# A change to a kernel

A Trainium2 kernel in raw Bass. Each change is traced through the code before it is run; then its result is given, and at the end why.

## The inputs

The reference program's inputs, by name, type and shape:

~~~text
L0_attn_x: float32 [2, 1024, 256]
L0_attn_Wq: float32 [256, 256]
L0_attn_Wk: float32 [256, 256]
L0_attn_Wv: float32 [256, 256]
L0_attn_Wo: float32 [256, 256]
L0_ffn_w_gate_up: float32 [2048, 256]
L0_ffn_w_down: float32 [256, 1024]
L1_attn_Wq: float32 [2048, 256]
L1_attn_Wk: float32 [512, 256]
L1_attn_Wv: float32 [512, 256]
L1_attn_Wo: float32 [256, 2048]
L1_attn_Wkc: float32 [32, 128]
L1_attn_Wgslc: float32 [16, 256]
L1_attn_Wgswa: float32 [16, 256]
L1_ffn_w_gate: float32 [1024, 256]
L1_ffn_w_up: float32 [1024, 256]
L1_ffn_w_down: float32 [256, 1024]
L2_attn_W_in: float32 [256, 4640]
L2_attn_b_in: float32 [4640]
L2_attn_conv_w: float32 [2560, 4]
L2_attn_conv_b: float32 [2560]
L2_attn_A_log: float32 [32]
L2_attn_D_param: float32 [32]
L2_attn_dt_bias: float32 [32]
L2_attn_norm_w: float32 [2048]
L2_attn_W_out: float32 [2048, 256]
L2_attn_b_out: float32 [256]
L2_attn_mup_vector: float32 [4640]
L2_ffn_w1: float32 [704, 256]
L2_ffn_w2: float32 [704, 256]
L2_ffn_w3: float32 [256, 704]
L3_attn_Ws: float32 [256, 32]
L3_attn_Wa: float32 [256, 32]
L3_attn_Wo: float32 [256, 256]
L3_attn_bo: float32 [256]
L3_ffn_router_w: float32 [256, 16]
L3_ffn_W1: float32 [16, 256, 512]
L3_ffn_W2: float32 [16, 512, 256]
~~~

## The kernel

This version passes the check below. Parts that the changes do not touch are left out, as marked.

~~~python
import numpy as np
from contextlib import ExitStack
import concourse.bass as bass
from concourse import mybir
F32 = mybir.dt.float32
U32 = mybir.dt.uint32
I32 = mybir.dt.int32
F32R = mybir.dt.float32r
ALU = mybir.AluOpType
ACT = mybir.ActivationFunctionType
AX = mybir.AxisListType
T = 2048
NT = 16
D = 256
NEG = -1.0e30
X0, XNT0, CONST0, WA0, WF0, WK0, EX0, END = 0, 4096, 8192, 9216, 22224, 28672, 52000, 53200
# ... lines 17 to 20 left out
    def __init__(self, sem, base):
        self.sem, self.base = sem, base
class Waits:
    def __init__(self, engine):
        self.engine, self.had = engine, {}
    def wait_ge(self, signal, n):
        n = n + signal.base if n > 0 else 0
        if n > self.had.get(signal.sem.name, 0):
            self.had[signal.sem.name] = n
            self.engine.wait_ge(signal.sem, n)
class Slots:
    def __init__(self, n):
        self.n, self.at, self.freed = n, -1, [None] * n
    def take(self, name, count):
        self.at = (self.at + 1) % self.n
        before, self.freed[self.at] = self.freed[self.at], (name, count)
        return self.at, before
class Order:
    def __init__(self):
        self.steps, self.count, self.no = [], {}, {}
    def add(self, *step):
        n = self.count.get(step[0], 0)
        self.count[step[0]] = n + 1
        self.no[step] = n
        self.steps.append(step)
class Tally:
    def __init__(self):
        self.n, self.at = 0, {}
    def add(self, *key):
        self.n += 1
        self.at[key] = self.n
class Net:
    def __init__(self, nc, ctx, ins, outs):
        self.nc, self.ctx, self.ins, self.outs = nc, ctx, ins, outs
# ... lines 55 to 59 left out
        self.rounded = ctx.enter_context(nc.sbuf_tensor("rounded", [128, END - R0], F32R))
# ... lines 61 to 66 left out
        self.X = self.sb(X0, 16, 256)
        self.XNT = self.sb(XNT0, 2, 2048)
# ... lines 69 to 74 left out
    def flag(self, name, total):
        if name not in self.sems:
            self.sems[name] = self.ctx.enter_context(self.nc.semaphore(name))
            self.made[name] = 0
        base = self.made[name]
        self.made[name] += total
        return Signal(self.sems[name], base)
# ... lines 82 to 90 left out
    def sbr(self, at, *shape):
        return self.view(self.rounded, at - R0, shape)
    def sbw(self, at, *shape):
        return self.view(self.whole, at, shape)
    def sb(self, at, *shape):
        if at >= R0:
            return self.view(self.back, at - R0, shape)
        return self.view(self.front, at, shape)
# ... lines 99 to 109 left out
class Barrier(Stage):
    def __init__(self, net):
        self.all = net.flag("all_done", 4)
# ... lines 113 to 126 left out
class Begin(Stage):
    def __init__(self, net):
        self.net = net
        self.blank = net.flag("blank", 2)
        self.const = net.flag("consts", 2)
# ... lines 132 to 148 left out
class Input(Stage):
    def __init__(self, net, arrived, groups):
        self.net, self.arrived, self.groups = net, arrived, groups
# ... lines 152 to 155 left out
class Load(Stage):
    def __init__(self, net, name, pairs, more=0):
        self.net, self.pairs, self.after = net, pairs, []
        self.total = 16 * (len(pairs) + more)
        self.arrived = net.flag(name, self.total)
    def sp(self, e, w):
        for signal, n in self.after:
            w.wait_ge(signal, n)
        for dst, src in self.pairs:
            e.dma_start(dst, self.net.ins[src]).then_inc(self.arrived.sem, 16)
class Norm(Stage):
    def __init__(self, net, XN=None, work=WK0, x=None, inside=False, last=6):
        self.net, self.XN, self.x, self.inside, self.last = net, XN, x, inside, last
        self.st = net.sb(work, 16, 6)
        self.mv = net.sb(work + 96, 16, 2)
        self.sd = net.sb(work + 128, 16)
        self.tmp = [net.sb(work + 256 + 256 * i, 256) for i in range(8)] if XN is None else None
        self.stat = net.flag("n_stat", 16)
        self.mean = net.flag("n_mean", 16)
        self.add = net.flag("n_eps", 4 if inside else 0)
        self.root = net.flag("n_root", 4)
        self.inv = net.flag("n_inv", 0 if inside else 4)
        self.xn = net.flag("n_xn", 16)
        self.turned = net.flag("n_turned", 16)
        self.out = net.flag("n_out", 4)
# ... lines 181 to 183 left out
        at = (self.last if g == 3 else 6) if self.inside else 2 * (g % 2)
# ... lines 185 to 203 left out
    def dve_stats(self, e, w, g):
        X, four = self.net.X, slice(4 * g, 4 * g + 4)
# ... lines 206 to 215 left out
    def dve_rows(self, e, w, g):
# ... lines 217 to 222 left out
        for i in range(4 * g, 4 * g + 4):
            if self.XN is None:
                w.wait_ge(self.turned, i - 7)
            e.tensor_scalar(self.row(i), self.net.X[:, i, :], self.mv[:, i, 0:1], self.sd[:, i:i + 1],
                            ALU.subtract, ALU.mult).then_inc(self.xn.sem, 1)
    def pool_root(self, e, w, g):
        sd = self.sd[:, 4 * g:4 * g + 4]
# ... lines 230 to 257 stand in the diff
        for step in self.order.steps:
            n = self.order.no[step]
            if step[0] == "up":
# ... lines 261 to 268 left out
                for k in range(2):
                    t = e.matmul(PS[:, 2 + n % 2, :], self.Wgu[:, k, 1024 + f * 128:1024 + f * 128 + 128],
                                 XNT[:, k, tok], start=(k == 0), stop=(k == 1))
                t.then_inc(self.u.sem, 1)
                if self.side:
                    self.side.pe_piece(e, w, n)
            elif step[0] == "turn":
# ... lines 276 to 287 stand in the diff
        for step in self.order.steps:
# ... lines 289 to 295 left out
    def dve(self, e, w):
        X, PS = self.net.X, self.net.PS
        for step in self.order.steps:
            n = self.order.no[step]
            if step[0] == "up":
# ... lines 301 to 313 stand in the diff
            elif step[0] == "down":
                _, tt, i = step
                x = X[:, tt * 4 + i:tt * 4 + i + 2, :]
# ... lines 317 to 322 left out
class Zeros0(Stage):
    def __init__(self, net, heads):
        self.net, self.h = net, heads
        self.done = net.flag("z_done", 4)
        self.ks = [net.flag("z_ones%d" % i, 1) for i in range(2)]
        self.qs = [net.flag("z_zeros%d" % i, 1) for i in range(2)]
    def dve(self, e, w):
        e.memset(self.h.KS[:, 0].bitcast(F32), 1.0).then_inc(self.ks[0].sem, 1)
    def zeros(self, e, i):
# ... lines 332 to 335 left out
        net, h = self.net, self.h
# ... lines 337 to 346 left out
class Heads0(Stage):
    def __init__(self, net):
        self.net = net
        sb, sbr = net.sb, net.sbr
        self.W = [[sb(WA0 + 512 * (2 * i + j), 2, 256) for j in range(2)] for i in range(2)]
# ... lines 352 to 358 stand in the diff
        self.ra = [sb(WA0 + 8704 + 512 * i, 512) for i in range(2)]
# ... lines 360 to 371 stand in the diff
        self.PT = [sb(at + 19200 + 2048 * i, 4, 512) for i in range(2)]
        self.wq = Load(net, "w_q", [(self.W[0][0], "l0_wq"), (self.W[0][1], "l0_wqs")])
        self.wk = Load(net, "w_k", [(self.W[1][0], "l0_wk"), (self.W[1][1], "l0_wks")])
        self.wt = Load(net, "w_turn", [(self.Tc, "l0_tc"), (self.Ts, "l0_ts")])
        self.wv = Load(net, "w_values", [(self.Wv, "l0_wv"), (self.Wo, "l0_wo")])
    FIRST, PROJ, TURN, OUT, BEGIN = (-0.05, 0.8), (-0.35, 0.5), 0.25, (0.05, 1.05), 0.2
    LAG = {"pe": {"mt": 0.15, "s2": -0.1, "pv": 0.05},
           "act": {"proj": 0.1, "v": -0.2, "s2": -0.15, "o": -0.05, "at": -0.2},
# ... lines 380 to 387 stand in the diff
                                              for o in self.orders]
        ring = Slots(3)
        self.slot = {}
        for step in p:
            if step[0] in ("v", "at"):
# ... lines 393 to 405 stand in the diff
    def order(self, engine):
        steps, lag = [], self.LAG[engine]
        length = [1 + q for _, _, _, q in self.units]
        begin = [self.BEGIN + sum(length[:u]) for u in range(17)]
        pe, act, dve, pool = (engine == k for k in ("pe", "act", "dve", "pool"))
        def add(t, *step):
            steps.append((t + lag.get(step[0], 0.0), len(steps), step))
        def proj(k, at, reach):
# ... lines 414 to 423 left out
        def first(u, at, reach):
            q = self.units[u][3]
            if u == 0:
                s1 = [(t, 0, h) for h in range(4) for t in range(4)]
            else:
                s1 = [(t, r, h) for t in range(4) for r in range(q + 1) for h in range(4)]
# ... lines 430 to 463 left out
        for b in range(2):
            for i in range(8):
                if pe or act:
                    add(begin[8] + 0.05 * i / 8 if b else -1.4 + 0.05 * i, "v", b, i)
        first(0, -1.0, 0.8)
        for u in range(16):
            second(u)
            if u < 15:
# ... lines 472 to 477 stand in the diff
                if pe or act:
                    add(t, "at", b, i)
# ... lines 480 to 485 stand in the diff
        c = j - 4 * self.units[u][3]
        return None if c < 0 else c * 128
    def begin(self, u, j):
        return self.cut(u, j) or 0
    def take(self, w, key):
        i, before = self.slot[key]
        if before:
            if "a" in before[0]:
                w.wait_ge(self.activations, self.an[before[1]])
            if "d" in before[0]:
                w.wait_ge(self.results, self.dn[before[1]])
        return self.net.PS[:, 5 + i, :]
    def bank(self, key):
        return self.net.PS[:, 5 + self.slot[key][0], :]
    def wait_set(self, w, u, h):
        z = u // 2
        if u == 0:
# ... lines 503 to 512 stand in the diff
        net, PS, XNT, P = self.net, self.net.PS, self.net.XNT, self.products
        for step in self.orders[0]:
# ... lines 515 to 517 left out
            elif kind == "proj":
# ... lines 519 to 521 left out
                if x > 0:
                    w.wait_ge(self.wk.arrived, self.wk.total)
# ... lines 524 to 529 left out
            elif kind == "v":
                _, b, i = step
                w.wait_ge(self.wv.arrived, self.wv.total)
                w.wait_ge(self.norm.out, 4 if b > 0 else i // 4 + 1)
                o = self.take(w, step)
                tok = slice(b * 1024 + i * 128, b * 1024 + i * 128 + 128)
# ... lines 536 to 541 stand in the diff
                nk = 128 * (4 * q + t4 + 1)
                n = min(512, nk - 512 * r)
                s = u // 2 % 2
                qt = slice((4 * q + t4) * 128, (4 * q + t4) * 128 + 128)
                o = self.take(w, step)
# ... lines 547 to 615 left out
    def act(self, e, w):
        PS, A = self.net.PS, self.activations
        for step in self.orders[1]:
# ... lines 619 to 625 left out
            elif kind == "scale":
                w.wait_ge(self.wq.arrived, self.wq.total)
                for i in range(2):
                    e.activation(self.W[0][i], self.W[0][i], ACT.Copy, scale=0.25).then_inc(self.scaled.sem, 1)
# ... lines 630 to 637 stand in the diff
                w.wait_ge(self.products, self.pn[step])
                if b > 0:
                    w.wait_ge(self.products, self.pn[self.last("pv", 7)])
                e.activation(self.V[:, i, 0:272].rearrange("p (h c) -> p h c", h=16)[:, :, 0:16],
                             self.bank(step)[:, 0:256].rearrange("p (h d) -> p h d", h=16), ACT.Copy).then_inc(A.sem, 1)
            elif kind == "mt":
# ... lines 644 to 649 left out
                t.then_inc(A.sem, 1)
# ... lines 651 to 672 left out
    def dve(self, e, w):
        D, X = self.results, self.net.X
        for step in self.orders[2]:
# ... lines 676 to 680 left out
            elif kind == "proj":
                _, k, x, tt, i = step
                o = slice(tt * 512, tt * 512 + 512)
                w.wait_ge(self.wt.arrived, self.wt.total)
                w.wait_ge(self.products, self.pn[step])
                if i == 0:
                    if tt or k:
                        before = (k, x, 0) if tt else (k - 1, x, 1)
                        w.wait_ge(self.pooled, self.gn[("proj", *before)])
                        w.wait_ge(self.activations, self.an[("proj", *before)])
                    e.tensor_tensor(self.ra[x], self.bank(step), self.Tc[:, o], ALU.mult).then_inc(D.sem, 1)
                else:
                    if (k, x, tt) != (0, 0, 0):
# ... lines 694 to 699 stand in the diff
                w.wait_ge(self.products, self.pn[step])
                if u > 1:
                    w.wait_ge(D, self.dn["max", u - 2])
                o, nm = self.bank(step), self.nm[u % 2][:, r, t, h:h + 1]
                if 512 * r + n == 128 * (4 * self.units[u][3] + t + 1):
                    w.wait_ge(self.zeros.done, 1)
                    e.tensor_tensor_reduce(o[:, 0:n], o[:, 0:n], self.causal[:, 512 - n:512], -1.0, 3.0e38, ALU.add, ALU.min,
                                           nm).then_inc(D.sem, 1)
                else:
                    e.tensor_reduce(nm, o[:, 0:n], AX.X, ALU.max, negate=True).then_inc(D.sem, 1)
            elif kind == "less":
                u = step[1]
                nm = self.nm[u % 2]
                w.wait_ge(D, self.dn["s1", u, 3, 1, 3])
                e.tensor_tensor(nm[:, 0], nm[:, 0], nm[:, 1], ALU.min).then_inc(D.sem, 1)
            elif kind == "high":
                u = step[1]
                w.wait_ge(self.zeros.done, 1)
                w.wait_ge(D, self.dn["less", u] if self.units[u][3] else self.dn["s1", u, 3, 0, 3])
# ... lines 719 to 734 left out
            elif kind == "recip":
                u = step[1]
                w.wait_ge(self.products, self.pn["ot", u])
                if u > 0:
                    w.wait_ge(D, self.dn["ot", u - 1])
# ... lines 740 to 751 left out
                                ALU.mult).then_inc(D.sem, 1)
            elif kind == "out":
# ... lines 754 to 759 stand in the diff
        for step in self.orders[3]:
            kind = step[0]
            if kind == "turn":
                _, k, x, tt = step
                w.wait_ge(self.results, self.dn["proj", k, x, tt, 0])
                w.wait_ge(self.results, self.dn["proj", k, x, tt, 1])
# ... lines 766 to 776 stand in the diff
                p = self.PT[j % 2][:, 2 * a:2 * a + 2, c:c + 128]
                w.wait_ge(self.activations, self.an[step])
                e.affine_select(out=p, in_=p, compare_op=ALU.is_ge, fill=0.0, base=0, pattern=[[0, 2], [1, 128]],
                                channel_multiplier=-1).then_inc(G.sem, 1)
# ... lines 781 to 789 stand in the diff
        i = 4 * (z % 2) + h
# ... lines 791 to 794 left out
    def move(self, e, w, z, h, o, signal):
        s = z % 2
        r = 64 if h < 2 else 0
        e.dma_start(self.QS[r:r + 64, s, h, o].bitcast(F32), self.rows(z, h, 0, o)).then_inc(signal.sem, 16)
        for i in (r, r + 32):
            e.dma_start(self.KS[i:i + 32, s, h, o].bitcast(F32), self.rows(z, h, 1, o)).then_inc(signal.sem, 16)
    def sp(self, e, w):
        halves = [slice(0, 512), slice(512, 1024)]
        self.keep(e, w, 0, 0, 0)
# ... lines 804 to 815 stand in the diff
        w.wait_ge(self.zeros.qs[1], 1)
        for h in range(4):
            self.move(e, w, 1, h, slice(0, 1024), self.moved[1][h])
        for z in range(2, 8):
            k, s = z // 2, z % 2
            if s == 0:
                for tt in range(2):
# ... lines 823 to 837 stand in the diff
        sb = net.sb
        self.Wk, self.Wv = sb(WA0, 2, 512), sb(WA0 + 1024, 2, 512)
        self.Tc, self.Ts = sb(WA0 + 2048, 1024), sb(WA0 + 11264, 1024)
        self.Wo = sb(WA0 + 3072, 16, 256)
        self.Wq = sb(WA0 + 7168, 2, 2048)
        self.Wg = sb(WA0 + 12288, 2, 32)
# ... lines 844 to 848 left out
        self.G = sb(WK0 + 13312, 16, 16)
        self.sg = sb(WK0 + 13568, 512)
        work = WK0 + 13568
        self.P = [sb(work + 4096 * i, 4, 1024) for i in range(2)]
        self.PT = [sb(work + 8192 + 512 * i, 512) for i in range(3)]
        self.st = [sb(net.misc + 32 * i, 4, 8) for i in range(2)]
        self.scale = float(np.float32(1.0) / np.sqrt(np.float32(128.0)))
        self.load = Load(net, "w_attn", [(self.Wk, "l1_wk"), (self.Wv, "l1_wv"), (self.Tc, "l1_tc"), (self.Ts, "l1_ts"),
                                         (self.Wg, "l1_wg"), (self.Wq, "l1_wq")])
        self.late = Load(net, "w_attn_out", [(self.Wo, "l1_wo")])
# ... lines 859 to 864 left out
    def plan(self, net, ffn, Wd, before):
        self.ffn, self.Wd, self.before = ffn, Wd, before
        self.units = [(G, qt) for G in range(8) for qt in range(8)]
        p, a, d, g = self.orders = [self.order(k) for k in ("pe", "act", "dve", "pool")]
        self.pn, self.an, self.dn, self.gn = [{s: i + 1 for i, s in enumerate(s for s in o if s[0] not in self.OWN)}
                                              for o in self.orders]
        ring = Slots(3)
        self.slot = {}
        for step in p:
# ... lines 874 to 885 left out
        self.products = net.flag("b_products", len(self.pn))
        self.activations = net.flag("b_activations", len(self.an))
        self.results = net.flag("b_dve_results", len(self.dn))
        self.pooled = net.flag("b_pool_results", len(self.gn))
        self.selected = net.flag("b_gate_first", 1)
    def order(self, engine):
        steps, lag = [], self.LAG[engine]
        pe, act, dve, pool = (engine == k for k in ("pe", "act", "dve", "pool"))
        def add(t, *step):
            steps.append((t + lag.get(step[0], 0.0), len(steps), step))
        def proj(t, *part):
# ... lines 897 to 925 left out
        for n, (G, qt) in enumerate(self.units):
# ... lines 927 to 947 left out
        for G in range(8):
# ... lines 949 to 969 left out
    def bank(self, key):
        return self.net.PS[:, 4 + self.slot[key][0], :]
    def take(self, w, key):
        before = self.slot[key][1]
        if before:
            if before[0] == "a":
                w.wait_ge(self.activations, self.an[before[1]])
            else:
                w.wait_ge(self.results, self.dn[before[1]])
        return self.bank(key)
    def last(self, n):
# ... lines 981 to 989 left out
    def pe(self, e, w):
        net, PS, XNT, P = self.net, self.net.PS, self.net.XNT, self.products
# ... lines 992 to 998 stand in the diff
                f.norm.pe_turn(e, w, 3)
            elif kind == "gate":
                o = self.take(w, step)
# ... lines 1002 to 1013 left out
            elif kind == "v":
# ... lines 1015 to 1021 stand in the diff
                t.then_inc(P.sem, 1)
            elif kind == "proj":
# ... lines 1024 to 1070 left out
    def act(self, e, w):
        PS, A = self.net.PS, self.activations
        for step in self.orders[1]:
# ... lines 1074 to 1109 left out
    def dve(self, e, w):
        X, D = self.net.X, self.results
        for step in self.orders[2]:
# ... lines 1113 to 1177 left out
    def pool(self, e, w):
        S = self.pooled
        for step in self.orders[3]:
# ... lines 1181 to 1202 left out
class Clear(Stage):
    def __init__(self, net):
        self.net = net
        self.zero = net.sb(CONST0 + 784, 128)
        self.spare = net.sb(CONST0 + 912, SLOTS, 2)
        self.blank = net.flag("clear_blank", 3)
        self.done = net.flag("clear_done", 48)
# ... lines 1210 to 1223 left out
        self.net = net
        sb, m = net.sb, net.misc
# ... lines 1226 to 1247 left out
        self.H = [sb(WK0 + 14352 + 64 * i, 64) for i in range(8)]
# ... lines 1249 to 1259 left out
        self.load = Load(net, "w_attn", [(self.Win, "l2_win"), (self.vec, "l2_vec"),
                                         (self.dv, "l2_dt"), (self.bout, "l2_bout")])
        self.late = Load(net, "w_attn_out", [(self.Wout, "l2_wout")])
class MambaSteps:
    def __init__(self, net, mem):
        self.net, self.m = net, mem
        s = net.flag
        self.mm = s("d_mm", 1)
        self.held = s("d_held", 1)
        self.back = s("d_back", 1)
        self.lin = s("d_lin", 4)
        self.exp = s("d_exp", 2)
        self.chain = s("d_chain", 15)
        self.a_in = s("d_a_in", 1)
        self.a = s("d_a", 1)
        self.turned = s("d_turned", 4)
        self.r = s("d_rows", 8)
        self.prod = s("d_products", 17)
        self.high = s("d_high", 4)
        self.W = [net.sb(WA0 + 13376 + 512 * i, 16, 32) for i in range(6)]
        self.wide = net.sb(WA0 + 13376 + 512 * 5, 512)
        self.rows = net.sb(WA0 + 16448, 1024)
    def pe_begin(self, e, w):
        net, m = self.net, self.m
# ... lines 1284 to 1295 left out
        net, j = self.net, n - 14
# ... lines 1297 to 1315 left out
        elif n in (20, 21):
# ... lines 1317 to 1326 left out
        net, m, W, c = self.net, self.m, self.W, self.lin
# ... lines 1328 to 1342 left out
        net, m, W, R, c = self.net, self.m, self.W, self.rows, self.chain
# ... lines 1344 to 1386 left out
        elif n in (22, 23):
# ... lines 1388 to 1400 left out
class MambaScan(Stage):
# ... lines 1402 to 1414 left out
    NORM = {"pe": {"turn": (32.5, 32.6, 33.3, 34.2)}, "act": {"xnt": (32.6, 32.7, 33.4, 34.3)},
# ... lines 1416 to 1418 left out
        self.net, self.m, self.norm, self.clear = net, mem, norm, clear
        conv, half = self.conv, self.half = [], []
# ... lines 1421 to 1429 left out
        beside = [k for kinds in self.NORM.values() for k in kinds]
        self.pn, self.an, self.dn, self.gn = [{s: i + 1 for i, s in enumerate(s for s in o if s[0] not in beside)}
                                              for o in (p, a, d, g)]
        ring_a, ring_b = Slots(2), Slots(3)
        self.slot = {}
        for step in p:
# ... lines 1436 to 1441 left out
        self.products = net.flag("m_products", len(self.pn))
        self.activations = net.flag("m_activations", len(self.an))
        self.results = net.flag("m_dve_results", len(self.dn))
# ... lines 1445 to 1447 left out
    A, B, S, Y = (0, 1), (2, 3, 4), 7, (5, 6)
    def order(self, engine):
        at, steps = self.AT[engine], []
        def add(t, *step):
            steps.append((t, len(steps), step))
# ... lines 1453 to 1472 left out
        for kind, places in self.NORM[engine].items():
# ... lines 1474 to 1495 left out
    def take(self, w, key, banks):
        i, before = self.slot[key]
        if before:
            engine, freed = before
            if engine == "a":
                w.wait_ge(self.activations, self.an[freed])
            else:
                w.wait_ge(self.results, self.dn[freed])
        return self.net.PS[:, banks[i], :]
    def bank(self, key, banks):
        return self.net.PS[:, banks[self.slot[key][0]], :]
    def pe(self, e, w):
        net, m, P = self.net, self.m, self.products
        ident, XNT = net.ident, net.XNT
        S = net.PS[:, self.S, :].rearrange("p (c d) -> p c d", c=8)
        for step in self.orders["pe"]:
# ... lines 1512 to 1646 left out
        net, m, A = self.net, self.m, self.activations
        for step in self.orders["act"]:
# ... lines 1649 to 1714 left out
    def dve(self, e, w):
        net, m, D = self.net, self.m, self.results
        S = net.PS[:, self.S, :].rearrange("p (c d) -> p c d", c=8)
        for step in self.orders["dve"]:
# ... lines 1719 to 1805 left out
        net, m, G = self.net, self.m, self.pooled
        e.memset(m.RAW[:, :, 0:3], 0.0).then_inc(self.blank.sem, 1)
        for step in self.orders["pool"]:
# ... lines 1809 to 1877 left out
    def __init__(self, net):
        self.net = net
        self.Q12 = net.sbr(R0 + 16960, 2, 1408)
        self.Q3 = net.sbr(R0 + 22080, 6, 256)
        W12, self.W3 = net.sb(R0 + 12608, 2, 1408), net.sb(R0 + 15424, 6, 256)
        self.W12 = W12
        self.all3 = ((W12[:, :, 0:704], self.Q12[:, :, 0:704]), (W12[:, :, 704:1408], self.Q12[:, :, 704:1408]),
                     (self.W3, self.Q3))
        self.tm = net.sb(WA0 + 9280, 1536)
        self.st = net.sb(WA0 + 10816, 12)
        self.load = Load(net, "w_ffn3", [(W12, "l2_w12"), (self.W3, "l2_w3")])
        self.sum = net.flag("q_sum", 3)
        self.all = net.flag("q_all", 1)
        self.gam = net.flag("q_gamma", 1)
        self.thr = net.flag("q_half", 2)
        self.low = net.flag("q_low", 3)
        self.high = net.flag("q_high", 3)
# ... lines 1895 to 1911 left out
        elif n in (8, 16, 24):
# ... lines 1913 to 1922 left out
        self.net, self.m, self.q, self.steps, self.before = net, mem, q, steps, before
        at = R0 + 256
        self.XP = [net.sbr(at + 2048 * i, 2, 2, 512) for i in range(2)]
        self.H = [net.sbr(at + 4096 + 1024 * i, 2, 512) for i in range(9)]
        self.tmp = [net.sb(at + 13312 + 512 * i, 512) for i in range(3)]
        self.prod = [net.sb(at + 14848 + 512 * i, 512) for i in range(3)]
        order = self.order = Order()
        order.add("split", 0)
        order.add("split", 1)
        for tt in range(5):
# ... lines 1933 to 1954 left out
        PS, q, norm = self.net.PS, self.q, self.before.norm
        for step in self.order.steps:
# ... lines 1957 to 1998 left out
        XNT = self.net.XNT
        for step in self.order.steps:
# ... lines 2001 to 2023 left out
        X, PS = self.net.X, self.net.PS
        for step in self.order.steps:
# ... lines 2026 to 2047 left out
        net = self.net
        for step in self.order.steps:
# ... lines 2050 to 2069 left out
    def __init__(self, net):
        sb = net.sb
        P0 = WA0
        self.Wsa = sb(P0, 2, 64)
        self.Wo = sb(P0 + 128, 2, 256)
        self.bo = sb(P0 + 640, 256)
        self.Wr = sb(P0 + 896, 2, 32)
        self.XN = sb(P0 + 1024, 16, 258)
        self.QT, self.KT = sb(P0 + 5152, 1024), sb(P0 + 6176, 1024)
        self.AW = P0 + 7200
        self.MW = MW = self.AW + 3584
        self.to1 = sb(MW + 4352, 16, 2)
        self.idx = sb(MW + 4384, 2, 16)
        self.tcol = sb(MW + 4416, SLOTS)
        assert MW + 4416 + SLOTS <= EW0
        self.G = [sb(MW + 258 * i, 258) for i in range(3)] + [sb(P0 + 1024 + 258 * i, 258) for i in range(5)]
        self.YT = sb(R0, 2, 16, 256)
        self.load = Load(net, "w_attn", [(self.Wsa, "l3_wsa"), (self.Wo, "l3_wo"), (self.bo, "l3_bo"),
                                         (self.Wr, "l3_wr")])
# ... lines 2089 to 2091 left out
    def __init__(self, net, first, last, signal=None):
        self.net, self.first, self.last = net, first, last
        self.arrived = signal or net.flag("w_experts", 32 * 16)
        self.after = []
# ... lines 2096 to 2103 left out
    def __init__(self, net, first, arrived, router, attend):
        self.net, self.first, self.arrived, self.router, self.attend = net, first, arrived, router, attend
# ... lines 2106 to 2115 left out
    def __init__(self, net, mem):
        self.net, self.m = net, mem
        self.added = net.flag("b_added", 16)
# ... lines 2119 to 2320 left out
class Attend3(Stage):
# ... lines 2322 to 2488 left out
    def dve(self, e, w):
        net, m, PS, X, D = self.net, self.m, self.net.PS, self.net.X, self.results
# ... lines 2491 to 2536 left out
class Experts(Stage):
    def __init__(self, net, mem, router, weights):
        self.net, self.m, self.router, self.weights = net, mem, router, weights
        at = mem.MW
        self.G = mem.G
        self.XT = [net.sbw(at + 776 + 256 * i, 256) for i in range(3)]
        self.HT = [net.sbw(at + 1544 + 512 * i, 512) for i in range(3)]
        self.Wup = [net.sbw(mem.AW - 2048 + 1024 * i, 2, 512) for i in range(3)]
        self.Yb = [net.sb(at + 3584 + 256 * i, 256) for i in range(3)]
        s = net.flag
        N = len(self.G)
        self.xin = [s("rows_dma%d" % i, 16 * len(range(i, SLOTS, N))) for i in range(N)]
        self.out = [s("e_out%d" % i, 16 * len(range(i, SLOTS, 3))) for i in range(3)]
        self.xp, self.xt, self.up, self.si = s("e_x_turned", SLOTS), s("e_xt", SLOTS), s("e_up", SLOTS), s("e_silu", SLOTS)
        self.dn, self.yc, self.wc = s("e_down", SLOTS), s("e_y", SLOTS), s("e_weights", SLOTS)
        self.col = {}
# ... lines 2553 to 2576 left out
    def pe(self, e, w):
        PS, whole, att = self.net.PS, self.net.whole, self.attend
        last = len(att.units) - 1
# ... lines 2580 to 2598 left out
    def act(self, e, w):
        PS = self.net.PS
        for n in range(-1, SLOTS + 1):
# ... lines 2602 to 2607 left out
            if s >= 0:
                w.wait_ge(self.dn, s + 1)
                w.wait_ge(self.out[s % 3], 16 * (s // 3))
                e.activation(self.Yb[s % 3], PS[:, 6 + s % 2, 0:256], ACT.Copy,
                             scale=self.g(s)[:, 257:258]).then_inc(self.yc.sem, 1)
# ... lines 2613 to 2647 left out
class Combine(Stage):
    def __init__(self, net, mem, experts):
        self.net, self.m, self.x = net, mem, experts
        self.got = [[net.flag("tile_dma%d" % (2 * g + n), 16) for n in range(2)] for g in range(4)]
        self.first = net.flag("c_first", 4)
        self.second = net.flag("c_second", 4)
        self.stored = net.flag("out", 64)
    def dve(self, e, w):
        X, Y = self.net.X, self.m.YT
        flat = lambda t: t.rearrange("p a b -> p (a b)")
        for g in range(4):
            t = slice(4 * g, 4 * g + 4)
            w.wait_ge(self.got[g][0], 16)
            e.tensor_tensor(flat(X[:, t, :]), flat(X[:, t, :]), flat(Y[:, 0, t, :]), ALU.add).then_inc(self.first.sem, 1)
            w.wait_ge(self.got[g][1], 16)
            w.wait_ge(self.first, g + 1)
            e.tensor_tensor(flat(X[:, t, :]), flat(X[:, t, :]), flat(Y[:, 1, t, :]), ALU.add).then_inc(self.second.sem, 1)
    def sp(self, e, w):
# ... lines 2666 to 2672 left out
        for g in range(4):
            t = slice(4 * g, 4 * g + 4)
            w.wait_ge(self.second, g + 1)
            e.dma_start(self.net.outs["out"][:, t, :], self.net.X[:, t, :]).then_inc(self.stored.sem, 16)
        w.wait_ge(self.stored, 64)
def stages(net):
    out = [Begin(net)]
    x = [net.flag("x_in%d" % g, 16) for g in range(4)]
# ... lines 2681 to 2703 stand in the diff
    scan = MambaScan(net, m, Norm(net, last.XN, CONST0 + 784, inside=True), clear)
    m = last
    weights = LoadExperts(net, 0, 3)
    m.load.after = [(scan.products, len(scan.pn))]
    weights.after = [(scan.activations, len(scan.an)), (scan.results, len(scan.dn)), (scan.pooled, len(scan.gn))]
# ... lines 2709 to 2801 left out
def kernel(**inputs):
# ... lines 2803 to 2807 left out
    ins = {k: nc.dram_tensor(k, v.shape, mybir.dt.from_np(v.dtype), kind="ExternalInput").ap()
           for k, v in arrays.items()}
    outs = {"out": nc.dram_tensor("out", (128, 16, 256), F32, kind="ExternalOutput").ap()}
# ... lines 2811 to 2813 left out
~~~

## The check

Each version is built for the chip and then run in the instruction-level simulator with its race detector on. The run must end, and the outputs must be finite and agree with the reference within bounds. A version can fail by a data race, a semaphore race, a deadlock, NaN or inf, wrong values, a read of memory that it has not written, or a refusal by the build. The simulator fills memory that was never written with NaN and refuses most reads of bytes that still belong to an earlier tile.

## Change 1, to the kernel above

~~~diff
--- before.py
+++ after.py
@@ -230,28 +230,32 @@
         w.wait_ge(self.add, g + 1)
         e.tensor_tensor(sd, sd, self.net.mhalf, ALU.pow).then_inc(self.root.sem, 1)
 class Ffn(Stage):
-    def __init__(self, net, Wgu, Wd, load, norm, work=WK0, side=None, leave=True):
+    def __init__(self, net, Wgu, Wd, load, norm, work=WK0, side=None, leave=True, t0=0):
+        self.t0, self.ups, self.downs = t0, 8 * (4 - t0), 2 * (4 - t0)
         self.net, self.Wgu, self.Wd, self.load, self.norm, self.side = net, Wgu, Wd, load, norm, side
         self.tmp = [net.sb(work + 512 * i, 512) for i in range(3)]
         self.H = [net.sb(work + 1536 + 4096 * i, 8, 512) for i in range(2)]
         self.order = Order()
-        for tt in range(5):
+        for tt in range(t0, 5):
             rest = [[("down", tt - 1, 0), ("down", tt - 1, 2), ("stats", tt - 1)], [("rows", tt - 1)],
-                    [("turn", tt - 1)], [("out", tt - 1)]] if tt else [[]] * 4
+                    [("turn", tt - 1)], [("out", tt - 1)]] if tt > t0 else [[]] * 4
             for f in range(8 if tt < 4 else 0):
                 self.order.add("up", tt, f)
+                if tt == t0 and f < 3 * t0:
+                    for kind in (("stats", "rows"), ("turn",), ("out",))[f % 3]:
+                        self.order.add(kind, f // 3)
                 if f in (2, 4, 5, 6):
                     for s in rest.pop(0):
                         self.order.add(*s)
             for r in rest[:1 if leave and tt == 4 else 4]:
                 for s in r:
                     self.order.add(*s)
-        self.g = net.flag("f_gate", 32)
-        self.u = net.flag("f_up", 32)
-        self.s = net.flag("f_silu", 32)
-        self.m = net.flag("f_mul", 32)
-        self.d = net.flag("f_down", 8)
-        self.x = net.flag("f_added", 8)
+        self.g = net.flag("f_gate", self.ups)
+        self.u = net.flag("f_up", self.ups)
+        self.s = net.flag("f_silu", self.ups)
+        self.m = net.flag("f_mul", self.ups)
+        self.d = net.flag("f_down", self.downs)
+        self.x = net.flag("f_added", self.downs)
     def pe(self, e, w):
         PS, XNT = self.net.PS, self.net.XNT
         w.wait_ge(self.load.arrived, self.load.total)
@@ -276,12 +280,12 @@
                 self.norm.pe_turn(e, w, step[1])
             elif step[0] == "down":
                 _, tt, i = step
-                w.wait_ge(self.m, 8 * tt + 8)
+                w.wait_ge(self.m, 8 * (tt - self.t0) + 8)
                 w.wait_ge(self.x, n - 1)
                 for j in range(2):
                     for k in range(8):
                         t = e.matmul(PS[:, 4 + n % 2, j * 256:j * 256 + 256],
-                                     self.H[tt % 2][:, k, (i + j) * 128:(i + j) * 128 + 128], self.Wd[:, k, :],
+                                     self.H[tt % 2][:, k, (i + j) * 128:(i + j) * 128 + 128], self.Wd[k],
                                      start=(k == 0), stop=(k == 7))
                 t.then_inc(self.d.sem, 1)
     def act(self, e, w):
@@ -301,13 +305,13 @@
                 _, tt, f = step
                 w.wait_ge(self.s, n + 1)
                 w.wait_ge(self.u, n + 1)
-                w.wait_ge(self.d, 2 * (tt - 1))
+                w.wait_ge(self.d, 2 * (tt - self.t0 - 1))
                 e.tensor_tensor(self.H[tt % 2][:, f, :], self.tmp[n % 3], PS[:, 2 + n % 2, :],
                                 ALU.mult).then_inc(self.m.sem, 1)
                 if self.side:
                     self.side.dve_piece(e, w, n)
             elif step[0] == "stats":
-                w.wait_ge(self.x, 2 * step[1] + 2)
+                w.wait_ge(self.x, 2 * (step[1] - self.t0) + 2)
                 self.norm.dve_stats(e, w, step[1])
             elif step[0] == "rows":
                 self.norm.dve_rows(e, w, step[1])
@@ -352,7 +356,6 @@
         self.Wv = sb(WA0 + 2048, 2, 256)
         self.Wo = sb(WA0 + 2560, 2, 256)
         self.Tc, self.Ts = (sb(WA0 + 3072 + 1024 * i, 1024) for i in range(2))
-        self.Wd = sb(WA0 + 3072, 8, 256)
         self.a = sb(WA0 + 5120, 8, 256)
         self.aT = sb(WA0 + 7168, 2, 2, 128)
         self.Os = [sb(WA0 + 7680 + 512 * i, 512) for i in range(2)]
@@ -360,12 +363,15 @@
         self.rb = sb(WA0 + 9728, 512)
         self.V = sb(WA0 + 10240, 8, 288)
         self.rc = sb(WA0 + 12544, 4, 4)
-        self.low = [sb(WF0 + 4096 + 1024 * i, 1024) for i in range(2)]
+        self.low = [sb(WF0 + 4096 + 512 * i, 512) for i in range(2)]
+        self.Wd = [sb(WF0 + 5120, 4, 256), sb(WK0 + 17408, 4, 256)]
+        self.H = [sb(at, 256) for at in (EX0 + 512, EX0 + 768, WA0 + 12560, WF0 + 6144)]
+        self.th = sb(WK0 + 18944, 256)
         self.nm = [sb(net.misc + 32 * i, 2, 4, 4) for i in range(2)]
         at = WK0
         self.QS = net.view(net.rounded, at - R0, (8, 1024)).rearrange("p (s h) t -> p s h t", s=2)
         self.KS = net.view(net.rounded, at + 8192 - R0, (8, 1024)).rearrange("p (s h) t -> p s h t", s=2)
-        self.high = [sbr(at + 16384 + 1024 * i, 1024) for i in range(2)]
+        self.high = [sbr(at + 16384 + 512 * i, 512) for i in range(2)]
         self.M = sbr(at + 18432, 4, 4, 32)
         self.causal = sb(EX0, 512)
         self.work = at + 19200
@@ -380,8 +386,8 @@
            "dve": {"mt": 0.1},
            "pool": {"turn": -0.05, "proj": 0.1, "s2": -0.3}}
     OWN = ("nturn", "warm", "scale", "nroot", "nout", "nstats", "nrows")
-    def plan(self, net, ffn, norm, zeros):
-        self.ffn, self.norm, self.zeros = ffn, norm, zeros
+    def plan(self, net, ffn, norm, zeros, Wgu):
+        self.ffn, self.norm, self.zeros, self.Wgu = ffn, norm, zeros, Wgu
         units = self.units = [(b, G, z, q) for b in range(2) for G in range(2) for z, q in ((0, 0), (0, 1), (1, 1), (1, 0))]
         p, a, d, g = self.orders = [self.order(k) for k in ("pe", "act", "dve", "pool")]
         self.pn, self.an, self.dn, self.gn = [{s: i + 1 for i, s in enumerate(s for s in o if s[0] not in self.OWN)}
@@ -393,13 +399,16 @@
                 self.slot[step] = ring.take("a", step)
             elif step[0] == "mt":
                 self.slot[step] = ring.take("ad", step)
-            elif step[0] in ("proj", "s1", "out", "ot"):
+            elif step[0] in ("proj", "s1", "out", "ot", "ff", "fd"):
                 self.slot[step] = ring.take("d", step)
         self.products = net.flag("a_products", len(self.pn))
         self.activations = net.flag("a_activations", len(self.an))
         self.results = net.flag("a_dve_results", len(self.dn))
         self.pooled = net.flag("a_pool_results", len(self.gn))
-        self.kept = [[net.flag("rows_dma%d" % (2 * k + tt), 4 * 16) for tt in range(2)] for k in range(4)]
+        self.kept = [[[net.flag("rows_dma%d" % (4 * k + 2 * tt + x), 2 * 16) for x in range(2)] for tt in range(2)]
+                     for k in range(4)]
+        self.wd_in = net.flag("w_down", 32)
+        self.half_done = net.flag("a_ffn_half", 32)
         self.begun = [net.flag("a_begun%d" % h, 48) for h in range(4)]
         self.moved = [[net.flag("tile_dma%d" % (4 * i + h), 48 + 3 * 64) for h in range(4)] for i in range(2)]
         self.scaled = net.flag("a_wq_scaled", 2)
@@ -472,6 +481,12 @@
                 first(u + 1, begin[u] + length[u] * self.FIRST[0], length[u] * self.FIRST[1])
             if u % 4 == 1 and u < 13:
                 proj(u // 4 + 1, begin[u] + length[u] * self.PROJ[0], length[u] * self.PROJ[1])
+        if not pool:
+            for i, t in enumerate(self.pieces(begin, length)):
+                add(t, "ff", i)
+            if not act:
+                for i in range(8):
+                    add(begin[2 * i + 1] + (0.5 * length[2 * i + 1] if i else -0.25), "fd", i)
         for b in range(2):
             for n, i in enumerate((0, 2, 4, 6)):
                 t = begin[8 * b + 8] + self.TURN + self.OUT[0] + (0.02 if b else self.OUT[1]) * n / 4
@@ -480,6 +495,11 @@
                 if pe or dve:
                     add(t, "out", b, i)
         return [s for _, _, s in sorted(steps)]
+    def pieces(self, begin, length):
+        at = [-0.07, -0.06, begin[0] - 0.04, begin[0] - 0.03]
+        for u in range(1, 15):
+            at += [begin[u] + 0.75 * length[u] + 0.14, begin[u + 1] + 0.01]
+        return at
     def blocks(self, u):
         return 4 * self.units[u][3] + 4
     def cut(self, u, j):
@@ -503,10 +523,11 @@
             w.wait_ge(self.begun[h], 48)
         else:
             w.wait_ge(self.moved[z % 2][h], 48 + 64 * (z // 2))
-    def wait_kept(self, w, k):
-        if k > 0:
-            for tt in range(2):
-                w.wait_ge(self.kept[k - 1][tt], 64)
+    def wait_kept(self, w, k, x, tt):
+        if tt > 0:
+            w.wait_ge(self.kept[k][0][x], 32)
+        elif k > 0:
+            w.wait_ge(self.kept[k - 1][1][x], 32)
     def last(self, kind, u):
         return (kind, u, self.blocks(u) - 1) + ((1,) if kind == "s2" else ())
     def pe(self, e, w):
@@ -536,6 +557,28 @@
                 for j in range(2):
                     t = e.matmul(o[:, 0:256], XNT[:, j, tok], self.Wv[:, j, :], start=(j == 0), stop=(j == 1))
                 t.then_inc(P.sem, 1)
+            elif kind == "ff":
+                t, f = step[1] // 4, 2 * (step[1] % 4)
+                w.wait_ge(self.ffn.arrived, self.ffn.total)
+                w.wait_ge(self.norm.out, t // 4 + 1)
+                o = self.take(w, step)
+                for side in range(2):
+                    for a in range(2):
+                        c = side * 1024 + (f + a) * 128
+                        at = side * 256 + a * 128
+                        for j in range(2):
+                            i = e.matmul(o[:, at:at + 128], self.Wgu[:, j, c:c + 128], XNT[:, j, t * 128:t * 128 + 128],
+                                         start=(j == 0), stop=(j == 1))
+                i.then_inc(P.sem, 1)
+            elif kind == "fd":
+                t = step[1]
+                w.wait_ge(self.wd_in, 32)
+                o = self.take(w, step)
+                w.wait_ge(self.results, self.dn["ff", 4 * t + 3])
+                for f in range(8):
+                    i = e.matmul(o[:, 0:256], self.H[f // 2][:, f % 2 * 128:f % 2 * 128 + 128],
+                                 self.Wd[f // 4][:, f % 4, :], start=(f == 0), stop=(f == 7))
+                i.then_inc(P.sem, 1)
             elif kind == "s1":
                 _, u, t4, r, h = step
                 q = self.units[u][3]
@@ -630,8 +673,13 @@
             elif kind == "proj":
                 _, k, x, tt = step
                 w.wait_ge(self.pooled, self.gn["turn", k, x, tt])
-                self.wait_kept(w, k)
-                e.activation(self.high[x][:, tt * 512:tt * 512 + 512], self.ra[x], ACT.Copy).then_inc(A.sem, 1)
+                self.wait_kept(w, k, x, tt)
+                e.activation(self.high[x], self.ra[x], ACT.Copy).then_inc(A.sem, 1)
+            elif kind == "ff":
+                w.wait_ge(self.products, self.pn[step])
+                if step[1] > 0:
+                    w.wait_ge(self.results, self.dn["ff", step[1] - 1])
+                e.activation(self.th, self.bank(step)[:, 0:256], ACT.Tanh, scale=0.5).then_inc(A.sem, 1)
             elif kind == "v":
                 _, b, i = step
                 w.wait_ge(self.zeros.done, 4)
@@ -694,6 +742,23 @@
                         before = (k, 0, tt) if x else (k, 1, 0) if tt else (k - 1, 1, 1)
                         w.wait_ge(self.pooled, self.gn[("turn", *before)])
                     e.tensor_tensor(self.rb, self.bank(step), self.Ts[:, o], ALU.mult).then_inc(D.sem, 1)
+            elif kind == "ff":
+                n = step[1]
+                H = self.H[n % 4]
+                w.wait_ge(self.activations, self.an[step])
+                if n > 3:
+                    w.wait_ge(self.products, self.pn["fd", n // 4 - 1])
+                e.scalar_tensor_tensor(H, self.th, 1.0, self.bank(step)[:, 0:256], ALU.add,
+                                       ALU.mult).then_inc(self.half_done.sem, 1)
+                w.wait_ge(self.half_done, n + 1)
+                e.scalar_tensor_tensor(H, H, 0.5, self.bank(step)[:, 256:512], ALU.mult, ALU.mult).then_inc(D.sem, 1)
+            elif kind == "fd":
+                t = step[1]
+                w.wait_ge(self.products, self.pn[step])
+                before = ("out", 0, t // 2 * 2)
+                if self.dn[before] < self.dn[step]:
+                    w.wait_ge(D, self.dn[before])
+                e.tensor_tensor(X[:, t, :], X[:, t, :], self.bank(step)[:, 0:256], ALU.add).then_inc(D.sem, 1)
             elif kind == "s1":
                 _, u, t, r, h = step
                 n = min(512, 128 * (4 * self.units[u][3] + t + 1) - 512 * r)
@@ -754,6 +819,9 @@
                 _, b, i = step
                 x = X[:, b * 8 + i:b * 8 + i + 2, :]
                 w.wait_ge(self.products, self.pn[step])
+                for t in range(i, i + 2 if b == 0 else i):
+                    if self.dn["fd", t] < self.dn[step]:
+                        w.wait_ge(D, self.dn["fd", t])
                 e.tensor_tensor(x, x, self.bank(step).rearrange("p (a b) -> p a b", a=2), ALU.add).then_inc(D.sem, 1)
     def pool(self, e, w):
         G = self.pooled
@@ -766,11 +834,10 @@
                 e.tensor_tensor(self.ra[x], self.ra[x], self.rb, ALU.add).then_inc(G.sem, 1)
             elif kind == "proj":
                 _, k, x, tt = step
-                o = slice(tt * 512, tt * 512 + 512)
                 w.wait_ge(G, self.gn["turn", k, x, tt])
                 w.wait_ge(self.activations, self.an[step])
-                self.wait_kept(w, k)
-                e.tensor_tensor(self.low[x][:, o], self.ra[x], self.high[x][:, o], ALU.subtract).then_inc(G.sem, 1)
+                self.wait_kept(w, k, x, tt)
+                e.tensor_tensor(self.low[x], self.ra[x], self.high[x], ALU.subtract).then_inc(G.sem, 1)
             elif kind == "s2":
                 _, u, j, a = step
                 c = self.cut(u, j)
@@ -781,9 +848,9 @@
     def keep(self, e, w, k, x, tt):
         o = slice(tt * 512, tt * 512 + 512)
         w.wait_ge(self.activations, self.an["proj", k, x, tt])
-        e.dma_start(self.half(k, x, 0)[..., o], self.high[x][:, o].bitcast(F32)).then_inc(self.kept[k][tt].sem, 16)
+        e.dma_start(self.half(k, x, 0)[..., o], self.high[x].bitcast(F32)).then_inc(self.kept[k][tt][x].sem, 16)
         w.wait_ge(self.pooled, self.gn["proj", k, x, tt])
-        e.dma_start(self.half(k, x, 1)[..., o], self.low[x][:, o]).then_inc(self.kept[k][tt].sem, 16)
+        e.dma_start(self.half(k, x, 1)[..., o], self.low[x]).then_inc(self.kept[k][tt][x].sem, 16)
     def half(self, k, x, part):
         return self.net.kh[k, :, :, part] if x else self.net.qh[k, :, part]
     def rows(self, z, h, x, o):
@@ -804,12 +871,16 @@
         self.keep(e, w, 0, 1, 0)
         w.wait_ge(self.zeros.ks[0], 1)
         w.wait_ge(self.zeros.qs[0], 1)
-        w.wait_ge(self.kept[0][0], 64)
+        for x in range(2):
+            w.wait_ge(self.kept[0][0][x], 32)
         for h in range(4):
             self.move(e, w, 0, h, halves[0], self.begun[h])
+        for i in range(2):
+            e.dma_start(self.Wd[i], self.net.ins["l0_wd"][:, 4 * i:4 * i + 4, :]).then_inc(self.wd_in.sem, 16)
         self.keep(e, w, 0, 0, 1)
         self.keep(e, w, 0, 1, 1)
-        w.wait_ge(self.kept[0][1], 64)
+        for x in range(2):
+            w.wait_ge(self.kept[0][1][x], 32)
         for h in range(4):
             self.move(e, w, 0, h, halves[1], self.moved[0][h])
         w.wait_ge(self.zeros.ks[1], 1)
@@ -823,15 +894,13 @@
                     for x in range(2):
                         self.keep(e, w, k, x, tt)
             for tt in range(2):
-                w.wait_ge(self.kept[k][tt], 64)
+                for x in range(2):
+                    w.wait_ge(self.kept[k][tt][x], 32)
             w.wait_ge(self.products, self.pn[self.last("s2", 2 * z - 3)])
             for h in range(4):
                 self.move(e, w, z, h, slice(0, 1024), self.moved[s][h])
                 q = self.QS[:, s, h, :].bitcast(F32)
                 e.dma_start(q[32 * h:32 * h + 2, :], q[32 * h + 2:32 * h + 4, :]).then_inc(self.moved[s][h].sem, 16)
-        w.wait_ge(self.results, self.dn["proj", 3, 1, 1, 0])
-        w.wait_ge(self.results, self.dn["proj", 3, 1, 1, 1])
-        e.dma_start(self.Wd, self.net.ins["l0_wd"]).then_inc(self.ffn.arrived.sem, 16)
 class Heads1(Stage):
     def __init__(self, net):
         self.net = net
@@ -992,7 +1061,7 @@
         f = self.before
         w.wait_ge(self.load.arrived, self.load.total)
         w.wait_ge(f.norm.out, 3)
-        w.wait_ge(f.x, 7)
+        w.wait_ge(f.x, f.downs - 1)
         for step in self.orders[0]:
             kind = step[0]
             if kind == "nturn":
@@ -1015,7 +1084,7 @@
                 _, b, i = step
                 o = self.take(w, step)
                 if (b, i) == (0, 1):
-                    w.wait_ge(f.x, 8)
+                    w.wait_ge(f.x, f.downs)
                 tok = slice(b * 1024 + i * 128, b * 1024 + i * 128 + 128)
                 for k in range(2):
                     t = e.matmul(o, XNT[:, k, tok], self.Wv[:, k, :], start=(k == 0), stop=(k == 1))
@@ -2681,23 +2750,23 @@
     h = Heads0(net)
     zeros = Zeros0(net, h)
     Wgu, Wd = net.sb(WF0, 2, 2048), net.sb(WF0 + 4096, 8, 256)
-    f = Load(net, "w_ffn", [(Wgu, "l0_wgu")], 1)
-    h.plan(net, f, Norm(net, work=h.work, x=x), zeros)
+    f = Load(net, "w_ffn", [(Wgu, "l0_wgu")])
+    h.plan(net, f, Norm(net, work=h.work, x=x), zeros, Wgu)
     out += [Input(net, x, (0,)), h.wq, Input(net, x, (1,)), h.wk, h.wt, Input(net, x, (2, 3)), h.wv, f, zeros, h, Barrier(net)]
     beside = WK0 + 9728
-    ffn = Ffn(net, Wgu, h.Wd, f, Norm(net, work=beside, inside=True, last=0))
+    ffn = Ffn(net, Wgu, [h.Wd[k // 4][:, k % 4, :] for k in range(8)], f, Norm(net, work=beside, inside=True, last=0), t0=2)
     h = Heads1(net)
     out += [h.load, ffn]
-    h.late.after = [(ffn.d, 8)]
+    h.late.after = [(ffn.d, ffn.downs)]
     clear = Clear(net)
     f = Load(net, "w_ffn", [(Wgu, "l1_wgu")], 1)
-    f.after = [(ffn.u, 32)]
+    f.after = [(ffn.u, ffn.ups)]
     out += [h.late, f, clear]
     h.plan(net, f, Wd, ffn)
     out += [h, Barrier(net)]
     m = Mamba(net)
     q = Quantize(net)
-    ffn = Ffn(net, Wgu, Wd, f, Norm(net, work=beside, inside=True), side=q)
+    ffn = Ffn(net, Wgu, [Wd[:, k, :] for k in range(8)], f, Norm(net, work=beside, inside=True), side=q)
     m.late.after = [(q.high, 3), (ffn.u, 32)]
     out += [q.load, m.load, ffn, m.late, Ternary(net, m, q, MambaSteps(net, m), ffn), Barrier(net)]
     last = Memory3(net)
~~~

### Trace

1. Hunks, in order.
 - `Ffn`: new `t0`, `ups`, `downs`; order starts at tt = t0 and interleaves stats/rows/turn/out for earlier groups; flag totals, `m`/`d`/`x` waits and `Wd[k]` follow.
 - `Heads0.__init__`: `low`/`high` halved to 512 words each; `Wd` split in two; new `H[4]`, `th`.
 - `plan`: "ff" and "fd" join the three-slot PSUM ring (banks 5 to 7); `kept` becomes 16 flags of 32; new `w_down`, `a_ffn_half`.
 - `order`/`pieces`: 32 "ff" steps (PE, ACT, DVE) and 8 "fd" steps (PE, DVE).
 - `wait_kept`: now per x and tt.
 - PE, ACT, DVE, Pool bodies: ff and fd added, proj uses the smaller buffers, "out" gains waits on fd.
 - SP: `Wd` loaded early, per-x kept waits, old load removed.
 - `Heads1`: waits on `f.downs`. `stages`: `Load` without `more`, t0=2, list-valued `Wd`.

2. `Ffn` with t0=2. ups = 16, downs = 4. At tt=2: f=0 adds stats 0 and rows 0, f=1 turn 0, f=2 out 0, f=3 stats 1 and rows 1, f=4 turn 1, f=5 out 1. At tt=3 the rest list brings down (2,0), (2,2), stats 2, rows 2, turn 2, out 2. At tt=4 `rest[:1]` leaves down (3,0), (3,2), stats 3. Three outs, so `w.wait_ge(f.norm.out, 3)` can be met. Stats waits are -2, 0, 2, 4 against a total of 4. The H reuse wait `2 * (tt - self.t0 - 1)` gives -2 and 0, right since H[0] and H[1] are each first used. With t0=0, `f < 3 * t0` is never true and the old order remains. The counts agree.

3. Space, in words.
 - `low` is WF0+4096 to 5120, `Wd[0]` 5120 to 6144, `H[3]` 6144 to 6400, below WK0 (WF0+6448).
 - `high` is WK0+16384 to 17408, `Wd[1]` 17408 to 18432, `M` to 18944, `th` to 19200, then `PT`.
 - `rc` ends at WA0+12560, where `H[2]` begins; it ends at 12816, below 13008.
 - `H[0]`, `H[1]` follow `causal` at EX0+512 and end at 53024, below 53200.
 Nothing printed within Heads0 overlaps. The place of `net.misc` and the value of `R0` are left out.

4. Does a Heads1 load overwrite `Wd[0]` or `Wd[1]` while `Ffn` still reads them? `Wd[0]` lies in the l1 `Wd` region. On SP, `h.late` stands before `f`, `clear` and `h`, and `h.late.after = [(ffn.d, ffn.downs)]` holds that queue until all four downs are done. `Wd[1]` overlaps Heads1's `P`; writes to it that depend on Heads1 PE products follow the downs, since the Trainium skill's TensorE page says matmuls start and complete in program order. The writers of `P` are left out. No fault shows.

5. Halved `high`/`low`. proj (k,x,1) waits `kept[k][0][x]` at 32, and (k,x,0) waits `kept[k-1][1][x]`. Each flag gets two DMAs of 16, so 32 means both landed. Can SP hang? For k=2, keep(2,·,0) follows the z=3 wait on the last s2 of unit 3; proj for k=2 is placed from begin[5]-0.7, after unit 3. For k=0, SP keeps tt=0 before it needs tt=1. No cycle here.

6. New operands. DVE's `scalar_tensor_tensor` has one PSUM input and one SBUF input, legal by the Trainium skill's PSUM page. ACT reads PSUM and writes `th`; the next tanh waits on DVE's previous "ff". H reuse waits `pn["fd", n // 4 - 1]`. The ring frees an ff bank on its second DVE instruction, which follows ACT's read. Bytes and operands hold.

7. The engines run these lists in order, so orders that differ between engines can close a cycle through the ring. Lengths are 1,2,2,1 repeated; begin[0]=0.2, begin[7]=11.2, begin[8]=12.2.
 - First trips: ff 0 to 3 stand at -0.07, -0.06, 0.16, 0.17; fd 0 at 1.2-0.25=0.95. The b=0 "v" steps stand at -1.4 to -1.05 on PE and 0.2 earlier on ACT, all before ff 0. No trouble.
 - Middle: u=1 gives ff 4 at 2.84 and ff 5 at 3.21; fd 1 at 5.7 follows ff 7 at 5.21, and ff 8 at 6.09 follows fd 1.
 - u=7 gives indices 16 and 17: 11.2+0.75+0.14=12.09 and 12.21.
 - Last: u=14 gives 30 and 31, before fd 7 in unit 15.

8. What else is near 12.09? `add(begin[8] + 0.05 * i / 8 if b else ..., "v", b, i)` puts v(1,0) to v(1,7) at 12.2 to 12.244 on PE. ACT's lag table has `"v": -0.2`, so there they stand at 12.0 to 12.044. "ff" has no lag on any engine. Hence PE has ff 16 before every v(1,·), while ACT has all eight v(1,·) before ff 16. Does the ring turn this into a cycle?

9. `ring = Slots(3)` serves v, at, mt, proj, s1, out, ot, ff and fd in PE order. ff 16 takes slot A; the third take after it gets slot A again. The eight v(1,·) are takes themselves, so that third take is v(1,2) at the latest. Unit 9's s1 begins at 12.2-0.05=12.15 and brings it forward.
 - There PE runs `take`: `if "d" in before[0]: w.wait_ge(self.results, self.dn[before[1]])` with before = ff 16.
 - DVE's ff 16 runs `w.wait_ge(self.activations, self.an[step])`, so needs ACT's ff 16.
 - ACT reaches ff 16 only after v(1,0) to v(1,7), each with `w.wait_ge(self.products, self.pn[step])`.
 - PE has not issued v(1,2), since it is held at or before it.
 PE waits on DVE, DVE on ACT, ACT on PE. `activations` and `products` are running counts in list order, so no other increment reaches those values first.

10. Could a hidden mt or s1 break the cycle? More takes between ff 16 and the v steps only move PE's stop earlier. In the old code no ring step before v(1,·) on PE carried an ff-style ACT read placed after v on ACT; an mt has no ACT lag, though its exact time is left out. The cycle does not rest on it.

11. The remaining places: `f` now totals 16 and the next "w_ffn" starts from base 16, consistent. "out" and fd order their X updates by `dn` whichever comes first. The number of semaphores cannot be formed from the printed lines.

12. Weighing: buffers, counts and operands hold as far as printed. The ff 16 against v(1,·) order closes a three-engine cycle through the ring on every schedule, since each list is fixed at build. The forecast is that the run stops for good near unit 8, before any output is stored.

Verdict before the run: it deadlocks (chance of passing: 5 in 100).

### Result

The version deadlocked.

~~~text
DeadlockException: Deadlock detected!
simulate(): machine quiescent with 60 timeline(s) still parked — deadlock:
  core 0 I-15510: parked on SemWait { wait: SyncWait { sync_type: semaphore, id: 124, ant_name: Some("a_products"), wait_mode: sem_ge_imm, wait_value: Some(424), wait_reg: None }, receive_overhead_ns: 4 }
  core 0 I-19396: parked on SemWait { wait: SyncWait { sync_type: semaphore, id: 125, ant_name: Some("a_activations"), wait_mode: sem_ge_imm, wait_value: Some(157), wait_reg: None }, receive_overhead_ns: 7 }
  core 0 I-2063: parked on SemWait { wait: SyncWait { sync_type: semaphore, id: 126, ant_name: Some("a_dve_results"), wait_mode: sem_ge_imm, wait_value: Some(298), wait_reg: None }, receive_overhead_ns: 29 }
[cut]
~~~

## Trying a fix

Steps 8 and 9 found it. In the cut message, `a_products` 424 is likely ACT at a v(1,·), `a_activations` 157 DVE at ff 16, `a_dve_results` 298 PE in `take`. The same slip catches ff 17 against v, and ff 18 and 19 against at(0,6).

~~~diff
--- before.py
+++ after.py
@@ -381,5 +381,5 @@
         self.wt = Load(net, "w_turn", [(self.Tc, "l0_tc"), (self.Ts, "l0_ts")])
         self.wv = Load(net, "w_values", [(self.Wv, "l0_wv"), (self.Wo, "l0_wo")])
-    FIRST, PROJ, TURN, OUT, BEGIN = (-0.05, 0.8), (-0.35, 0.5), 0.25, (0.05, 1.05), 0.2
+    FIRST, PROJ, TURN, OUT, BEGIN = (-0.05, 0.8), (-0.35, 0.5), 0.25, (0.05, 0.7), 0.2
     LAG = {"pe": {"mt": 0.15, "s2": -0.1, "pv": 0.05},
            "act": {"proj": 0.1, "v": -0.2, "s2": -0.15, "o": -0.05, "at": -0.2},
@@ -474,5 +474,5 @@
             for i in range(8):
                 if pe or act:
-                    add(begin[8] + 0.05 * i / 8 if b else -1.4 + 0.05 * i, "v", b, i)
+                    add(begin[8] + 0.05 * i / 8 + (0.1 if act else 0.0) if b else -1.4 + 0.05 * i, "v", b, i)
         first(0, -1.0, 0.8)
         for u in range(16):
@@ -499,5 +499,5 @@
         at = [-0.07, -0.06, begin[0] - 0.04, begin[0] - 0.03]
         for u in range(1, 15):
-            at += [begin[u] + 0.75 * length[u] + 0.14, begin[u + 1] + 0.01]
+            at += [begin[u] + 0.75 * length[u] + 0.14, begin[u + 1] + (0.05 if u == 7 else 0.01)]
         return at
     def blocks(self, u):
~~~

ACT's v(1,·) moves to 12.1 to 12.144, after ff 16 at 12.09; ff 17 moves to 12.25, after PE's last v at 12.244. at(0,6) moves from 13.2875 to 13.025, before ff 18 and 19 on both engines. Counts and space stay. The risk is left-out s2, pv and mt times that the moved steps may cross, or a race not reached before. A pass is more likely than not. Chance of passing: 72 in 100.

The patched version passed the check.

The pass confirms that the three edits together remove the deadlock in the simulator; it was not run on a chip. The counts 424, 157 and 298 cannot be recounted from the printed lines, but their three flags are those of the cycle. No edit was tested alone. By the printed lists ff 17 closes a cycle of its own: the third take after it on PE is v(1,4) at the latest, while ACT has all eight v(1,·) before it. Whether ff 18 and 19 against at(0,6) closed another rests on left-out s1 and proj times. The patch cures the fault; it draws the b=0 "at" and "out" steps closer together. Moving ff 18 and 19 in `pieces` instead was not tried.

## Why change 1 failed

The rule comes from the code: each engine runs a fixed list, and a ring slot is taken again only after its earlier step has been read. An ACT reader must therefore not stand behind a step that PE issues only after reusing that slot. Before the change, no ff step stood among the v and "at" steps, whose `-0.2` lags moved them together. The waits are real semaphore waits, so a chip would likely hang too.

The trace in hindsight. The forecast of a deadlock was right. Steps 8 and 9 decided it, and they hold.

Step 8 did not follow ff 17, which at 12.21 stands before v(1,2) on PE but after it on ACT, nor ff 18 and ff 19. Those stand at 13.09 and 13.21, before at(0,6) at 13.2875 on PE, but after it on ACT, where it is at 13.0875. Step 10's remark on the old code leans on left-out mt times.

Steps 3, 4 and 11 leave open `net.misc`, `R0`, the writers of `P` and the semaphore number. The patched version keeps those lines, so its pass settles them as far as the check goes.

To carry over. When a new step joins a shared PSUM ring in lists sorted by time, compare its place on each engine, after the lags, against every other step that waits on another engine, whether or not that step uses the ring. A cycle closes where the step that must read a slot before it is freed stands, on its engine, behind a step that waits for work which PE issues only after that slot's next take.
